# A change to a kernel

A Trainium2 kernel in raw Bass. Each change is traced through the code before it is run; then its result is given, and at the end why.

## The inputs

The reference program's inputs, by name, type and shape:

~~~text
x: float32 [16, 1024, 512]
ctx_1024: float32 [16, 64, 512]
fside_Bx16_0: float32 [16, 16]
L0_xattn_ln1_w: float32 [512]
L0_xattn_ln1_b: float32 [512]
L0_xattn_ln2_w: float32 [512]
L0_xattn_ln2_b: float32 [512]
L0_xattn_Wq: float32 [512, 1024]
L0_xattn_Wkv: float32 [512, 2048]
L0_xattn_Wout: float32 [1024, 512]
L0_ffn_weight: float32 [512, 512]
L0_ffn_aux_weight1: float32 [512, 512]
L0_ffn_aux_weight2: float32 [512, 512]
L0_ffn_bias: float32 [512]
~~~

## The kernel

This version passes the check below. Parts that the changes do not touch are left out, as marked.

~~~python
from contextlib import ExitStack
import numpy as np
import concourse.bass as bass
from concourse import mybir
F32 = mybir.dt.float32
F32R = mybir.dt.float32r
ALU = mybir.AluOpType
ACT = mybir.ActivationFunctionType
AX_X = mybir.AxisListType.X
P = 128
BANK = 512
EPS = 1e-5
B, ROWS, D = 16, 1024, 512
CTX, H, DH = 64, 16, 64
INNER = H * DH
PAIRS = H // 2
DC = D // P
TPB = ROWS // P
T = B * TPB
# ... lines 20 to 29 stand in the diff
            return ctx.enter_context(nc.sbuf_tensor(name, [P, cols], dt))
        def sem(name):
            return ctx.enter_context(nc.semaphore(name))
        M_hi, M_lo = sb("M_hi", DC * INNER, F32R), sb("M_lo", DC * INNER, F32R)
        N_hi, N_lo = sb("N_hi", PAIRS * D, F32R), sb("N_lo", PAIRS * D, F32R)
        Wq_hi, Wq_lo = sb("Wq_hi", PAIRS * D, F32R), sb("Wq_lo", PAIRS * D, F32R)
        Wo_hi, Wo_lo = sb("Wo_hi", PAIRS * D, F32R), sb("Wo_lo", PAIRS * D, F32R)
        W3_hi, W3_lo = sb("W3_hi", DC * D, F32R), sb("W3_lo", DC * D, F32R)
        bd = sb("bd", PAIRS * 2 * P, F32R)
        ku_hi, ku_lo = sb("ku_hi", PAIRS * CTX, F32R), sb("ku_lo", PAIRS * CTX, F32R)
        xT_hi, xT_lo = sb("xT_hi", D, F32R), sb("xT_lo", D, F32R)
        x2T_hi, x2T_lo = sb("x2T_hi", D, F32R), sb("x2T_lo", D, F32R)
        with nc.sbuf_tensor("stage_more", [P, 4 * D], F32) as stage_more:
            pass
        pT_hi, pT_lo = sb("pT_hi", INNER, F32R), sb("pT_lo", INNER, F32R)
        half_ones = [sb(f"half_ones{i}", P, F32R) for i in range(2)]
        ident = sb("ident", P)
        ffn_bias_row = sb("ffn_bias_row", D)
        fs = sb("fs", B * PAIRS)
        F_fac = sb("F_fac", B * PAIRS)
        U_fac = sb("U_fac", B * PAIRS)
# ... lines 51 to 58 stand in the diff
        row_sum = [sb(f"row_sum{i}", H) for i in range(2)]
        row_inv = [sb(f"row_inv{i}", H) for i in range(2)]
        area = sb("area", 15 * D)
        def carve():
            at = [0]
            def take(cols):
                at[0] += cols
                assert at[0] <= 15 * D
                return area[:, at[0] - cols:at[0]]
            return take
        take = carve()
        stage = [take(2 * D) for _ in range(3)]
        ctx_in = [take(D) for _ in range(3)]
        kv_out = [take(D) for _ in range(2)]
        ln1_w_row, ln1_b_row, ln2_w_row, ln2_b_row = (take(D) for _ in range(4))
# ... lines 74 to 89 stand in the diff
        def passes(eng, ps, pairs, wait_lo=None, last=True):
            n = 0
            for sh, _, mh, ml in pairs:
                for mv in (mh, ml):
                    mm = eng.matmul(ps, sh, mv, start=(n == 0), stop=False)
                    n += 1
            if wait_lo:
                wait_lo()
            for k, (_, sl, mh, _) in enumerate(pairs):
                mm = eng.matmul(ps, sl, mh, start=False, stop=(k == len(pairs) - 1))
            return mm
        RING_W = 5
        stage = stage + [stage_more[:, i * 2 * D:(i + 1) * 2 * D] for i in range(2)]
        wk_v = wkv.rearrange("(k p) (s n) -> s k p n", p=P, s=2)
        pairs_of = lambda w: w.rearrange("(g k p) n -> g p k n", p=P, k=2)
        A1, A2, W = pairs_of(aux1T), pairs_of(aux2), pairs_of(ffn_wT)
        WQ, WO = pairs_of(wqT), pairs_of(wout)
# ... lines 107 to 113 left out
        WQ_FIRST = len(chunks)
        chunks += [(WQ[g], Wq_hi, Wq_lo, g * 1024, "w3") for g in range(4)]
        chunks += [(WO[g], Wo_hi, Wo_lo, g * 1024, "k") for g in range(4)]
        CHUNKS = len(chunks)
        turn_bank, prod_ps = banks[0:4], banks[4:8]
        CTX_TILES = B * CTX // P
# ... lines 120 to 134 stand in the diff
            steps += [("kv", n)] + beside.get(n, [])
        kv_where = lambda n: (n // 16, (n // 8) % 2, n % 8)
# ... lines 137 to 142 stand in the diff
            "s_cbn", "s_cag", "s_cv", "s_crs", "s_cz", "s_czw", "s_czb"))
        s_a12, s_w3, s_turn = ([sem(f"{n}{w}") for w in ("", "_hi", "_lo")] for n in ("s_a12", "s_w3", "s_turn"))
        s_kv, s_kvo = sem("s_kv"), sem("s_kvo")
        s_kvst = [sem(f"s_kvst{i}") for i in range(2)]
        def evacuated(step, i):
            if step == "turn":
                cut = lambda y: y.rearrange("p (k r) -> p k r", k=DC)
                return [cut(y[:, :])[:, :, i * P:(i + 1) * P] for y in (N_hi, N_lo)] + [cut(turn_bank[i % 4][:])]
            hi, lo, col = (Wq_hi, Wq_lo, 2048) if step == "a12" else (W3_hi, W3_lo, 0)
            return [y[:, col + i * D:col + (i + 1) * D] for y in (hi, lo)] + [prod_ps[i][:]]
        sems_of = {"a12": s_a12, "w3": s_w3, "turn": s_turn}
        def setup_sp(sp):
            def load_chunk(c):
                at_least(sp, s_slo, c - RING_W + 1)
                dst, src = stage[c % RING_W], chunks[c][0]
                if len(src.shape) == 3:
                    dst = dst.rearrange("p (k n) -> p k n", k=2)
                sp.dma_start(dst, src).then_inc(s_stage[c % RING_W], 16)
            def load_row(row, dst, s):
                sp.dma_start(dst, row.rearrange("(a n) -> a n", a=1).to_broadcast([P, D])).then_inc(s, 16)
# ... lines 163 to 165 left out
            load_row(ln1_w, ln1_w_row, s_ln1)
            load_row(ln1_b, ln1_b_row, s_ln1)
            load_chunk(3)
            sp.dma_start(ident[:], ident_in).then_inc(s_ident, 16)
            for c in range(4, 10):
                load_chunk(c)
            load_row(ln2_w, ln2_w_row, s_rows)
            load_row(ln2_b, ln2_b_row, s_rows)
            load_row(ffn_bias, ffn_bias_row[:], s_rows)
            sp.dma_start(fs[:], fs_cols).then_inc(s_rows, 16)
            for c in range(10, 15):
                load_chunk(c)
            for step, i in steps:
                if step == "split" and 10 <= i and i + RING_W < CHUNKS:
                    load_chunk(i + RING_W)
                if step == "kv":
                    which, half, p = kv_where(i)
                    sp.wait_ge(s_kvo, i + 1)
                    sp.dma_start(kv_scratch[which, p, :, half * 8:half * 8 + 8, :],
                                 kv_out[i % 2].rearrange("p (b j) -> p b j", b=8)).then_inc(s_kvst[i % 2], 16)
                if step == "k0":
                    for q in s_kvst:
                        sp.wait_ge(q, 16 * 8)
                    sp.wait_ge(s_fold, 4)
                    load_k(sp, 0)
                if step == "x0":
# ... lines 192 to 199 stand in the diff
            ctx_t = ctx_rows.rearrange("(n p) d -> n p d", p=P)
            for i in range(3):
                pool.dma_start(ctx_in[i], ctx_t[i]).then_inc(s_ctx[i], 16)
            pool.wait_ge(s_const, 1)
            for step, i in steps:
                if step == "load":
                    pool.wait_ge(s_turn[0], i - 2)
                    pool.dma_start(ctx_in[i % 3], ctx_t[i]).then_inc(s_ctx[i % 3], 16)
                if step == "stats":
                    pool.wait_ge(s_cv, i + 1)
                    at_least(pool, s_cz, i)
                    pool.tensor_tensor(rs1[:], var1[:], minus_half[:], ALU.pow).then_inc(s_crs, 1)
                if step == "norm":
# ... lines 213 to 216 left out
                    pool.tensor_tensor(z, z, ln1_w_row, ALU.mult).then_inc(s_czw, 1)
                    pool.wait_ge(s_czw, i + 1)
                    pool.tensor_tensor(z, z, ln1_b_row, ALU.add).then_inc(s_czb, 1)
                if step == "k0":
                    pool.wait_ge(s_fac, 3)
                    k_prepare_pool(pool, 0)
                    ku_split_lo(pool, 0)
                if step == "x0":
                    pow1(pool, 0)
        def setup_act(act):
# ... lines 227 to 234 stand in the diff
                        act.wait_ge(s_w3[0], 4)
                    if gate == "k":
                        act.wait_ge(s_kv, 16)
                    act.copy(hi[:, col:col + 1024], stage[i % RING_W]).then_inc(s_shi, 1)
                if step in sems_of:
                    made, to_hi, _ = sems_of[step]
                    hi, _, ps = evacuated(step, i)
                    act.wait_ge(made, i + 1)
                    act.copy(hi, ps).then_inc(to_hi, 1)
                if step == "kv":
                    act.wait_ge(s_kv, i + 1)
                    at_least(act, s_kvst[i % 2], 16 * (i // 2))
                    act.copy(kv_out[i % 2], prod_ps[i % 4][:]).then_inc(s_kvo, 1)
                if step == "k0":
                    k_prepare_act(act, 0)
        def setup_dve(dve):
# ... lines 251 to 257 left out
            for step, i in steps:
                if step == "stats":
                    at_least(dve, s_cz, i)
                    dve.wait_ge(s_ctx[i % 3], 16 * (i // 3 + 1))
                    dve.bn_stats(bn1[:], ctx_in[i % 3]).then_inc(s_cbn, 1)
                    dve.wait_ge(s_cbn, i + 1)
                    dve.bn_aggr(mv1[:], bn1[:]).then_inc(s_cag, 1)
                    dve.wait_ge(s_cag, i + 1)
                    dve.tensor_scalar(var1[:], mv1[:, 1:2], EPS, None, ALU.add).then_inc(s_cv, 1)
                if step == "norm":
                    dve.wait_ge(s_crs, i + 1)
                    dve.tensor_scalar(ctx_in[i % 3], ctx_in[i % 3], mv1[:, 0:1], rs1[:, 0:1],
                                      ALU.subtract, ALU.mult).then_inc(s_cz, 1)
                if step == "split":
                    _, hi, lo, col, _ = chunks[i]
                    src = stage[i % RING_W]
                    dve.wait_ge(s_shi, i + 1)
                    dve.tensor_tensor(lo[:, col:col + 1024], src, hi[:, col:col + 1024].bitcast(F32),
                                      ALU.subtract).then_inc(s_slo, 1)
                if step in sems_of:
                    _, to_hi, to_lo = sems_of[step]
                    hi, lo, ps = evacuated(step, i)
                    dve.wait_ge(to_hi, i + 1)
                    dve.tensor_tensor(lo, ps, hi.bitcast(F32), ALU.subtract).then_inc(to_lo, 1)
                if step == "fold":
                    c = WQ_FIRST + i
                    src = stage[c % RING_W]
# ... lines 285 to 287 left out
                    dve.wait_ge(s_stage[c % RING_W], 16 * (c // RING_W + 1))
                    for k in range(2):
                        at_least(dve, s_bq, 2 * i + k)
                        dve.scalar_tensor_tensor(out=ctx_in[2], in0=src[:, k * D:(k + 1) * D], scalar=1.0,
                                                 in1=ln2_b_row, op0=ALU.mult, op1=ALU.mult,
                                                 accum_out=bq[:, 2 * i + k:2 * i + k + 1]).then_inc(s_bq, 1)
# ... lines 294 to 299 stand in the diff
                    v = lambda a: a[:].rearrange("p (b q) -> p b q", q=PAIRS)
                    dve.tensor_tensor(v(U_fac), v(F_fac), bq[:].unsqueeze(1).to_broadcast([P, B, PAIRS]),
                                      ALU.mult).then_inc(s_fac, 1)
                    dve.wait_ge(s_fac, 2)
                    dve.scalar_tensor_tensor(out=U_fac[:], in0=fs[:], scalar=SCALE, in1=U_fac[:],
                                             op0=ALU.mult, op1=ALU.add).then_inc(s_fac, 1)
                if step == "k0":
# ... lines 307 to 313 stand in the diff
                    ks = (2 * i, 2 * i + 1)
                    st = lambda y, k: y[:, k * D + m * P:k * D + (m + 1) * P]
                    mo = lambda y, k: y[:, k * D:(k + 1) * D]
                    pe.wait_ge(s_shi, 2 * i + 2)
                    for m in range(4):
# ... lines 319 to 327 left out
                if step == "w3":
# ... lines 329 to 331 left out
                    st = lambda y, k: y[:, 2048 + k * D + i * P:2048 + k * D + (i + 1) * P]
                    mo = lambda y, k: y[:, 2048 + k * D:2048 + (k + 1) * D]
                    passes(pe, prod_ps[i][:], [(st(M_hi, k), st(M_lo, k), mo(Wq_hi, k), mo(Wq_lo, k))
                                               for k in range(DC)]).then_inc(s_w3[0], 1)
                if step == "turn":
                    if i == 0:
                        pe.wait_ge(s_ident, 16)
                    at_least(pe, s_turn[2], i - 3)
                    pe.wait_ge(s_czb, i + 1)
                    for k in range(DC):
                        tr = pe.transpose(turn_bank[i % 4][:, k * P:(k + 1) * P], ctx_in[i % 3][:, k * P:(k + 1) * P], ident[:])
                    tr.then_inc(s_turn[0], 1)
                if step == "kv":
# ... lines 345 to 347 left out
                    if i == 16:
                        pe.wait_ge(s_slo, WQ_FIRST)
# ... lines 350 to 353 left out
                    else:
                        pe.wait_ge(s_kvo, i - 3)
                    w = (M_hi, M_lo) if which else (Wo_hi, Wo_lo)
                    st = lambda y, k: y[:, k * INNER + p * P:k * INNER + (p + 1) * P]
                    mo = lambda y, k: y[:, k * 1024 + half * BANK:k * 1024 + (half + 1) * BANK]
                    passes(pe, prod_ps[i % 4][:], [(st(w[0], k), st(w[1], k), mo(N_hi, k), mo(N_lo, k))
                                                   for k in range(DC)]).then_inc(s_kv, 1)
        two = lambda name: [sem(f"{name}{i}") for i in range(2)]
# ... lines 362 to 370 stand in the diff
        s_pT, s_pTh, s_pTl = two("s_pT"), two("s_pTh"), two("s_pTl")
        s_o, s_x2, s_f, s_fb, s_th, s_y = (sem(n) for n in ("s_o", "s_x2", "s_f", "s_fb", "s_th", "s_y"))
        s_m, s_mh, s_mr, s_mq, s_mlg, s_mlv = (sem(n) for n in ("s_m", "s_mh", "s_mr", "s_mq", "s_mlg", "s_mlv"))
        s_n, s_nh, s_nl = sem("s_n"), sem("s_nh"), sem("s_nl")
        s_bi, s_bs = two("s_bi"), sem("s_bs")
        s_ku, s_ks, s_kuh, s_kh, s_kp = (sem(n) for n in ("s_ku", "s_ks", "s_kuh", "s_kh", "s_kp"))
        s_kul = sem("s_kul")
        s_vh, s_vp = sem("s_vh"), sem("s_vp")
        heads = lambda a: a.rearrange("p (h j) -> p h j", j=CTX)
        half_of = lambda a, q: a[:, q * BANK:(q + 1) * BANK]
# ... lines 381 to 385 left out
            return bd[:, (2 * p + part) * P:(2 * p + part + n) * P]
        def dense(y, half):
            return y[half * DH:(half + 1) * DH, :].rearrange("p (q j) -> p q j", j=CTX)
        def of_batch(y, b):
            return y[:, bass.ds(b * PAIRS, PAIRS)].unsqueeze(2).to_broadcast([P, PAIRS, CTX])
# ... lines 391 to 396 stand in the diff
            src = kv_scratch[which].rearrange("q p b j -> b p q j")[bass.ds(b, 1)].rearrange("o p q j -> (o p) q j")
            sp.dma_start(kvf.rearrange("p (q j) -> p q j", j=CTX), src).then_inc(s, 16)
        def load_k(sp, b):
            at_least(sp, s_vp, b)
            load_kv(sp, 0, b, s_kin)
        def load_v(sp, b):
            sp.wait_ge(s_kp, b + 1)
            load_kv(sp, 1, b, s_vin)
        def k_prepare_pool(pool, b):
            pool.wait_ge(s_kin, 16 * b + 16)
            q = lambda a: a.rearrange("p (q j) -> p q j", j=CTX)
            pool.tensor_tensor(q(kus), q(kvf), of_batch(U_fac, b), ALU.mult).then_inc(s_ku, 1)
            pool.wait_ge(s_ku, b + 1)
            pool.tensor_tensor(q(kvf), q(kvf), of_batch(F_fac, b), ALU.mult).then_inc(s_ks, 1)
        def ku_split_lo(pool, b):
            pool.wait_ge(s_kuh, b + 1)
            pool.tensor_tensor(ku_lo[:], kus, ku_hi[:].bitcast(F32), ALU.subtract).then_inc(s_kul, 1)
        def diag_lo(dve, s_hi, s_done, b):
            dve.wait_ge(s_hi, b + 1)
            for half in range(2):
                last = dve.tensor_tensor(diag(1, half), dense(kvf, half), diag(0, half).bitcast(F32), ALU.subtract)
            last.then_inc(s_done, 1)
        def k_prepare_act(act, b):
            at_least(act, s_bi[1], b)
            act.wait_ge(s_ku, b + 1)
            act.copy(ku_hi[:], kus).then_inc(s_kuh, 1)
            at_least(act, s_n, 8 * b)
            act.wait_ge(s_ks, b + 1)
            for half in range(2):
                last = act.copy(diag(0, half), dense(kvf, half))
            last.then_inc(s_kh, 1)
        def v_prepare_act(act, b):
            act.wait_ge(s_vin, 16 * b + 16)
            act.wait_ge(s_m, 16 * b + 16)
            for half in range(2):
                last = act.copy(diag(0, half), dense(kvf, half))
# ... lines 433 to 447 left out
        def fold_m_pe(pe, b8, cs, free=lambda c: None):
            for c in cs:
# ... lines 450 to 456 left out
                for i in range(2):
                    p = 2 * g + i
                    st = lambda y: y[:, p * D + dc * P:p * D + (dc + 1) * P]
# ... lines 460 to 463 left out
        def bias_pe(pe, b8):
            pe.wait_ge(s_kul, b8 // 8 + 1)
            for half in range(2):
                pe.matmul(bias_ps[half][:], half_ones[half][:], ku_hi[:], start=True, stop=False)
                pe.matmul(bias_ps[half][:], half_ones[half][:], ku_lo[:], start=False, stop=True).then_inc(s_bi[half], 1)
        def m_act(act, b8, cs):
            for c in cs:
                act.wait_ge(s_m, 2 * b8 + c + 1)
                if c % 2 == 0:
# ... lines 473 to 475 left out
                    act.copy(in_pairs(m_cross[k % 2]), m_ps(c, 1)).then_inc(s_mq, 1)
                act.copy(m_part(M_hi, c), m_ps(c, 0)).then_inc(s_mh, 1)
        def m_dve(dve, b8, cs):
            for c in cs:
# ... lines 480 to 486 left out
                dve.tensor_tensor(rest, m_ps(c, 0), m_part(M_hi, c, F32), ALU.subtract).then_inc(s_mr, 1)
                if c % 2:
                    dve.wait_ge(s_mr, 2 * b8 + c + 1)
                    dve.tensor_tensor(m_part(M_lo, c), m_ps(c, 1), rest, ALU.add).then_inc(s_mlv, 1)
        def m_pool(pool, b8, ks):
            for k in ks:
                pool.wait_ge(s_mr, 2 * b8 + 2 * k + 1)
                pool.wait_ge(s_mq, b8 + k + 1)
                pool.tensor_tensor(m_part(M_lo, 2 * k), in_pairs(m_rest_g[k % 2]), in_pairs(m_cross[k % 2]),
                                   ALU.add).then_inc(s_mlg, 1)
        def fold_n_pe(pe, b8, ps, free):
            pe.wait_ge(s_vp, b8 // 8 + 1)
            for p in ps:
# ... lines 500 to 503 left out
                mo = lambda y: y[:, p * D:(p + 1) * D]
                passes(pe, fold_ps[p % 4][:], [(bd_cols(p, 0), bd_cols(p, 1), mo(Wo_hi), mo(Wo_lo))]).then_inc(s_n, 1)
        def fold_hi(act, b8, cs, produced, done, dst):
            for c in cs:
                act.wait_ge(produced, b8 + c + 1)
                act.copy(dst(c), fold_ps[c % 4][:]).then_inc(done, 1)
        def fold_lo(dve, b8, cs, produced, done, hi, lo):
            for c in cs:
                dve.wait_ge(produced, b8 + c + 1)
                dve.tensor_tensor(lo(c), fold_ps[c % 4][:], hi(c).bitcast(F32), ALU.subtract).then_inc(done, 1)
        def bias_copy(dve, b8):
            for half in range(2):
                dve.wait_ge(s_bi[half], b8 // 8 + 1)
                last = dve.tensor_copy(bias.rearrange("p (q s j) -> p q s j", s=2, j=CTX)[:, :, half, :],
                                       bias_ps[half][:].rearrange("p (q j) -> p q j", j=CTX))
# ... lines 519 to 531 stand in the diff
                tr = pe.transpose(ps[:, k * P:(k + 1) * P], src[:, k * P:(k + 1) * P], ident[:])
# ... lines 533 to 559 stand in the diff
                        attn=not known or 1 <= t <= T, chain=not known or t >= 2,
                        fold_m=m == 7 and (not known or t + 1 < T), fold_n=m == 0 and (not known or t < T),
                        more=not known or t + TPB < T)
        def ended(t, m):
            back = [2]
            if isinstance(t, int):
                back = [] if t < 2 or t == T else [2] if t < T else [3, 2]
            return [(t - k, (m - k) % RING) for k in back]
        def slot_sp(sp, t, m):
            has = parts(t, m)
            if has["more"] and m == 2:
                load_k(sp, (t + 6) // 8)
            if has["chain"]:
                sp.wait_ge(s_y, t - 1)
# ... lines 574 to 579 stand in the diff
        def slot_pe(pe, t, m):
            has = parts(t, m)
            first = isinstance(t, int) and t == 0
            attn_first = isinstance(t, int) and t == T
            if has["scores"]:
                pe.wait_ge(s_xTh, t + 1)
                for q in range(2):
                    if m == 0:
                        pe.wait_ge(s_mlg, t + 4 * q + 4)
                        pe.wait_ge(s_mlv, t + 4 * q + 4)
                        m_bank_read(pe, t, 12 + q)
                    if m == 1:
                        pe.wait_ge(s_nl, t + 4 + q)
                    at_least(pe, s_sb[q], t)
                    mo = lambda y, k: y[:, k * INNER + q * BANK:k * INNER + (q + 1) * BANK]
# ... lines 595 to 604 stand in the diff
                st = lambda y, k: y[:, k * P:(k + 1) * P]
                mo = lambda y, k: y[:, k * D:(k + 1) * D]
                def before_lo():
                    if has["fold_m"]:
                        fold_m_pe(pe, t + 1, (0, 1), lambda c: pe.wait_ge(s_sb[c], t + 1))
                    pe.wait_ge(s_x2Tl, t - 1)
# ... lines 611 to 617 stand in the diff
            if has["attn"]:
                if m == 1:
                    pe.wait_ge(s_nl, t + 7)
                for q in range(2):
                    pe.wait_ge(s_p[q], t)
                    at_least(pe, s_pTl[q], t - 1)
                    turn(pe, pT_ps[q], half_of(S[(m - 1) % 2], q), s_pT[q])
            if has["chain"] and not attn_first:
                chain()
            if has["attn"]:
# ... lines 628 to 634 stand in the diff
                              lambda c: pe.wait_ge(s_pTl[c - 2], t))
                    if quarter == 0:
                        pe.wait_ge(s_bs, t // 8 + 1)
                if has["attn"]:
                    q, ks = quarter // 2, (2 * quarter, 2 * quarter + 1)
                    pe.wait_ge(s_pTh[q], t)
                    for k in ks:
                        for mv in (N_hi, N_lo):
                            pe.matmul(O_ps[:], pT_hi[:, k * P:(k + 1) * P], n_cols(mv, k),
                                      start=(k == 0 and mv is N_hi), stop=False)
                    pe.wait_ge(s_pTl[q], t)
                    for k in ks:
# ... lines 647 to 658 stand in the diff
            first = isinstance(t, int) and t == 0
            attn_first = isinstance(t, int) and t == T
            def exp(q):
                act.wait_ge(s_sub[q], t + 1)
                s = half_of(S[m % 2], q)
                act.activation(s, s, ACT.Exp).then_inc(s_ex[q], 1)
            def x2T_hi_part():
                act.wait_ge(s_x2T, t - 1)
                at_least(act, s_f, t - 2)
                act.copy(x2T_hi[:], x2T_ps[:]).then_inc(s_x2Th, 1)
            if has["chain"] and not attn_first:
                x2T_hi_part()
            if has["attn"]:
                at_least(act, s_o, t - 1)
                for q in range(2):
                    act.wait_ge(s_pT[q], t)
                    act.copy(half_of(pT_hi, q), pT_ps[q][:]).then_inc(s_pTh[q], 1)
            if has["chain"] and attn_first:
                x2T_hi_part()
            if has["scores"]:
                exp(0)
                if first:
                    fold_hi(act, t, range(4), s_n, s_nh, N_fold[2])
                exp(1)
            if has["fold_n"] and not first:
                v_prepare_act(act, t // 8)
            if has["more"] and m == 4:
                k_prepare_act(act, (t + 4) // 8)
            if has["fold_m"]:
                m_act(act, t + 1, range(10))
            for u, _ in ended(t, m):
                act.wait_ge(s_fb, u + 1)
                act.activation(hid, hid, ACT.Tanh).then_inc(s_th, 1)
# ... lines 692 to 698 stand in the diff
                fold_hi(act, t, range(4 * first, 8), s_n, s_nh, N_fold[2])
        def slot_dve(dve, t, m):
            has = parts(t, m)
            first = isinstance(t, int) and t == 0
            r2 = (m - 2) % RING
            attn_first = isinstance(t, int) and t == T
            def x2T_lo_part():
                dve.wait_ge(s_x2Th, t - 1)
                at_least(dve, s_f, t - 2)
                dve.tensor_tensor(x2T_lo[:], x2T_ps[:], x2T_hi[:].bitcast(F32), ALU.subtract).then_inc(s_x2Tl, 1)
            def pT_lo_part():
                at_least(dve, s_o, t - 1)
                for q in range(2):
                    dve.wait_ge(s_pTh[q], t)
                    dve.tensor_tensor(half_of(pT_lo, q), pT_ps[q][:], half_of(pT_hi, q).bitcast(F32),
                                      ALU.subtract).then_inc(s_pTl[q], 1)
# ... lines 715 to 728 stand in the diff
                                  ALU.max).then_inc(s_mx[q], 1)
            if has["chain"]:
                dve.wait_ge(s_o, t - 1)
                dve.tensor_tensor(xr[r2], O_ps[:], xr[r2], ALU.add).then_inc(s_x2, 1)
# ... lines 733 to 748 stand in the diff
                read_scores(1)
            for u, _ in ended(t, m)[:-1]:
                add_bias(u)
            if has["chain"] and not attn_first:
# ... lines 753 to 763 stand in the diff
                x2T_lo_part()
            if has["fold_n"] and not first:
# ... lines 766 to 772 stand in the diff
                m_dve(dve, t + 1, range(2))
            if has["scores"]:
                for q in range(2):
                    hs = slice(q * H2, (q + 1) * H2)
                    dve.wait_ge(s_ex[q], t + 1)
                    dve.tensor_reduce(row_sum[m % 2][:, hs], heads(half_of(S[m % 2], q)), AX_X, ALU.add).then_inc(s_sum[q], 1)
                    if has["fold_m"]:
                        m_dve(dve, t + 1, range(2 + 2 * q, 4 + 2 * q))
                    dve.wait_ge(s_sum[q], t + 1)
                    dve.reciprocal(row_inv[m % 2][:, hs], row_sum[m % 2][:, hs]).then_inc(s_inv[q], 1)
            for u, _ in ended(t, m)[-1:]:
                add_bias(u)
            if has["more"] and m == 4:
                diag_lo(dve, s_kh, s_kp, (t + 4) // 8)
# ... lines 787 to 793 stand in the diff
                fold_lo(dve, t, range(8), *N_fold)
        def slot_pool(pool, t, m):
            has = parts(t, m)
            def by_head(q, row, op, s_wait, s_done):
                s = heads(half_of(S[m % 2], q))
                pool.wait_ge(s_wait[q], t + 1)
                pool.tensor_tensor(s, s, row[m % 2][:, q * H2:(q + 1) * H2].unsqueeze(2).to_broadcast([P, H2, CTX]),
# ... lines 801 to 807 stand in the diff
            if has["following"]:
                pow1(pool, t + 1)
            if has["scores"]:
                by_head(1, row_max, ALU.subtract, s_mx, s_sub)
            if has["fold_m"]:
                m_pool(pool, t + 1, range(1))
            if has["scores"]:
                by_head(0, row_inv, ALU.mult, s_inv, s_p)
            if has["fold_m"]:
                m_pool(pool, t + 1, range(1, 3))
            if has["scores"]:
                by_head(1, row_inv, ALU.mult, s_inv, s_p)
            if has["fold_m"]:
                m_pool(pool, t + 1, range(3, 5))
            for u, r2 in ended(t, m):
                pool.wait_ge(s_th, u + 1)
                pool.tensor_tensor(xr[r2], xr[r2], hid, ALU.add).then_inc(s_y, 1)
            if has["fold_m"]:
# ... lines 826 to 830 left out
        def run(eng, slot):
# ... lines 832 to 836 left out
            for t in range(T - 6, T + 2):
                slot(eng, t, t % TPB)
        with nc.Block() as block:
            @block.sync
            def _(sp):
                setup_sp(sp)
                run(sp, slot_sp)
                for r in range(RING):
                    sp.wait_ge(s_xout[r], 16 * (T // RING))
# ... lines 846 to 870 stand in the diff
                run(dve, slot_dve)
            @block.gpsimd
            def _(pool):
                setup_pool(pool)
                m_pool(pool, 0, range(8))
                run(pool, slot_pool)
def kernel(x, ctx_1024, fside_Bx16_0, L0_xattn_ln1_w, L0_xattn_ln1_b, L0_xattn_ln2_w, L0_xattn_ln2_b,
           L0_xattn_Wq, L0_xattn_Wkv, L0_xattn_Wout, L0_ffn_weight, L0_ffn_aux_weight1, L0_ffn_aux_weight2,
           L0_ffn_bias):
    import concourse.bacc as bacc
    from concourse.bass_utils import run_bass_kernel_spmd
    fs_cols = np.ascontiguousarray(
        np.repeat(np.asarray(fside_Bx16_0).reshape(B, PAIRS, 2).transpose(2, 0, 1).reshape(2, 1, B * PAIRS), P // 2, axis=1)
# ... lines 884 to 889 stand in the diff
        "ln2_w": np.ascontiguousarray(L0_xattn_ln2_w), "ln2_b": np.ascontiguousarray(L0_xattn_ln2_b),
        "wqT": np.ascontiguousarray(np.asarray(L0_xattn_Wq).T),
        "wkv": np.ascontiguousarray(L0_xattn_Wkv), "wout": np.ascontiguousarray(L0_xattn_Wout),
        "ffn_wT": np.ascontiguousarray(np.asarray(L0_ffn_weight).T),
        "aux1T": np.ascontiguousarray(np.asarray(L0_ffn_aux_weight1).T),
        "aux2": np.ascontiguousarray(L0_ffn_aux_weight2),
        "ffn_bias": np.ascontiguousarray(L0_ffn_bias),
        "ident_in": np.eye(P, dtype=np.float32),
# ... lines 898 to 901 left out
    out = nc.dram_tensor("y_dram", (B, ROWS, D), F32, kind="ExternalOutput").ap()
    build(nc, *args, out)
    r = run_bass_kernel_spmd(nc, [{f"{name}_dram": a for name, a in arrays.items()}], core_ids=[0])
    return r.results[0]["y_dram"]
~~~

## The check

Each version is built for the chip and then run in the instruction-level simulator with its race detector on. The run must end, and the outputs must be finite and agree with the reference within bounds. A version can fail by a data race, a semaphore race, a deadlock, NaN or inf, wrong values, a read of memory that it has not written, or a refusal by the build. The simulator fills memory that was never written with NaN and refuses most reads of bytes that still belong to an earlier tile.

## Change 1, to the kernel above

~~~diff
--- before.py
+++ after.py
@@ -20,10 +20,11 @@
 RING = 4
 SCALE = DH ** -0.5
 assert DH == CTX == P // 2 and D == BANK and INNER == 2 * BANK and TPB == 8 and TPB % RING == 0
-def build(nc, x, ctx_rows, fs_cols, ln1_w, ln1_b, ln2_w, ln2_b, wqT, wkv, wout, ffn_wT, aux1T, aux2,
+def build(nc, x, x_turned, ctx_rows, fs_cols, ln1_w, ln1_b, ln2_w, ln2_b, wqT, wkv, wout, ffn_wT, aux1T, aux2,
           ffn_bias, ident_in, out):
     kv_scratch = nc.dram_tensor("kv_scratch", (2, PAIRS, P, B, CTX), F32, kind="Internal").ap()
     x_t = x.rearrange("b (n p) d -> (b n) p d", p=P)
+    xT_t = x_turned
     out_t = out.rearrange("b (n p) d -> (b n) p d", p=P)
     with ExitStack() as ctx:
         def sb(name, cols, dt=F32):
@@ -51,8 +52,8 @@
         bq = sb("bq", PAIRS)
         minus_half = sb("minus_half", 1)
         zero_col = sb("zero_col", 1)
-        bn1, bn2 = sb("bn1", 6), sb("bn2", 6)
-        mv1, mv2 = sb("mv1", 2), sb("mv2", 2)
+        bn1, bn2, bn_w = sb("bn1", 6), sb("bn2", 6), sb("bn_w", 6)
+        mv1, mv2, mv_w = sb("mv1", 2), sb("mv2", 2), sb("mv_w", 2)
         var1, var2 = sb("var1", 1), sb("var2", 1)
         rs1, rs2 = sb("rs1", 1), sb("rs2", 1)
         row_max = [sb(f"row_max{i}", H) for i in range(2)]
@@ -74,16 +75,17 @@
         take = carve()
         xr = [take(D) for _ in range(RING)]
         S = [take(INNER) for _ in range(2)]
-        xn, x2n, hid = take(D), take(D), take(D)
+        xT = [take(D) for _ in range(2)]
+        hid = take(D)
         bias = take(INNER)
         kvf, kus = take(PAIRS * CTX), take(PAIRS * CTX)
         m_rest_v, m_cross, m_rest_g = ([y[:, i * 2 * P:(i + 1) * 2 * P] for i in range(2)]
                                        for y in (kus, S[0][:, 0:BANK], S[0][:, BANK:INNER]))
         banks = [ctx.enter_context(nc.psum_tensor(f"bank{i}", [P, BANK], F32)) for i in range(8)]
         S_ps, pT_ps = banks[0:2], banks[2:4]
-        xT_ps, x2T_ps, O_ps, F_ps = banks[4:8]
+        spare_ps, x2T_ps, O_ps, F_ps = banks[4:8]
         fold_ps = S_ps + pT_ps
-        bias_ps = (O_ps, xT_ps)
+        bias_ps = (O_ps, spare_ps)
         def at_least(eng, s, n):
             if not isinstance(n, int) or n > 0:
                 eng.wait_ge(s, n)
@@ -120,15 +122,15 @@
         pe_steps = [("mix", 0), ("mix", 1), ("turn", 0), ("turn", 1), ("w3", 0), ("w3", 1), ("turn", 2),
                     ("w3", 2), ("turn", 3), ("w3", 3)]
         steps = [("split", 0), ("split", 1), ("stats", 0), ("norm", 0), ("split", 2), ("split", 3), ("stats", 1),
-                 ("norm", 1), ("split", 4), ("split", 5), ("a12", 0), ("a12", 1), ("stats", 2), ("a12", 2), ("a12", 3),
+                 ("norm", 1), ("center", 4), ("split", 4), ("center", 5), ("split", 5), ("a12", 0), ("a12", 1), ("stats", 2), ("a12", 2), ("a12", 3),
                  ("turn", 0), ("load", 3), ("norm", 2), ("turn", 1), ("load", 4), ("split", 6), ("split", 7),
                  ("stats", 3), ("norm", 3), ("w3", 0), ("split", 8), ("stats", 4), ("w3", 1), ("norm", 4), ("split", 9),
                  ("turn", 2), ("load", 5),
                  ("w3", 2), ("turn", 3), ("load", 6), ("w3", 3), ("stats", 5), ("norm", 5)]
         beside = {0: [("turn", 4), ("load", 7), ("stats", 6), ("norm", 6)], 1: [("split", 10)], 2: [("stats", 7), ("norm", 7), ("split", 11)],
                   3: [("turn", 5)], 4: [("split", 12)], 5: [("turn", 6)], 6: [("turn", 7)],
-                  7: [("split", 13), ("fold", 0)], 15: [("factors", 0)], 22: [("k0", 0)], 27: [("x0", 0)]}
-        beside |= {8 + 2 * g: [("split", WQ_FIRST + g)] + [("fold", g + 1)] * (g < 3) for g in range(4)}
+                  7: [("split", 13), ("fold", 0), ("center", 14)], 15: [("factors", 0)], 22: [("k0", 0)], 27: [("x0", 0)]}
+        beside |= {8 + 2 * g: [("split", WQ_FIRST + g)] + [("fold", g + 1), ("center", WQ_FIRST + g + 1)] * (g < 3) for g in range(4)}
         beside |= {17 + g: [("split", WQ_FIRST + 4 + g)] for g in range(4)}
         for n in range(4 * PAIRS):
             pe_steps += [("kv", n)] + {0: [("turn", 4)], 2: [("turn", 5)], 4: [("turn", 6)], 5: [("turn", 7)]}.get(n, [])
@@ -137,6 +139,8 @@
         s_const, s_ones, s_ident, s_ln1, s_rows = (sem(n) for n in ("s_const", "s_ones", "s_ident", "s_ln1", "s_rows"))
         s_stage = [sem(f"s_stage{i}") for i in range(RING_W)]
         s_ctx = [sem(f"s_ctx{i}") for i in range(3)]
+        CENTERED = {c: n for n, c in enumerate((4, 5, *range(WQ_FIRST, WQ_FIRST + 4)))}
+        s_wbn, s_wag, s_wc = sem("s_wbn"), sem("s_wag"), sem("s_wc")
         s_bq, s_fold, s_fac = sem("s_bq"), sem("s_fold"), sem("s_fac")
         s_shi, s_slo = sem("s_shi"), sem("s_slo")
         s_cbn, s_cag, s_cv, s_crs, s_cz, s_czw, s_czb = (sem(n) for n in (
@@ -192,8 +196,11 @@
                     sp.wait_ge(s_slo, CHUNKS)
                     load_x(sp, 0, 0)
                     load_x(sp, 1, 1)
+                    sp.wait_ge(s_bq, 2 * 4)
+                    load_xT(sp, 0, 0)
             for q in s_kvst:
                 sp.wait_ge(q, 16 * 16)
+            load_xT(sp, 1, 1)
             load_v(sp, 0)
         def setup_pool(pool):
             pool.memset(minus_half[:], -0.5).then_inc(s_const, 1)
@@ -227,8 +234,8 @@
             for step, i in steps:
                 if step == "split":
                     _, hi, _, col, gate = chunks[i]
-                    if WQ_FIRST <= i < WQ_FIRST + 4:
-                        act.wait_ge(s_fold, i - WQ_FIRST + 1)
+                    if i in CENTERED:
+                        act.wait_ge(s_wc, 2 * CENTERED[i] + 2)
                     else:
                         act.wait_ge(s_stage[i % RING_W], 16 * (i // RING_W + 1))
                     if gate == "w3":
@@ -294,6 +301,19 @@
                     dve.wait_ge(s_bq, 2 * i + 2)
                     v = src.rearrange("p (k n) -> p k n", k=2)
                     dve.tensor_tensor(v, v, ln2_w_row.unsqueeze(1).to_broadcast([P, 2, D]), ALU.mult).then_inc(s_fold, 1)
+                if step == "center":
+                    dve.wait_ge(s_stage[i % RING_W], 16 * (i // RING_W + 1))
+                    if i >= WQ_FIRST:
+                        dve.wait_ge(s_fold, i - WQ_FIRST + 1)
+                    for k in range(2):
+                        n = 2 * CENTERED[i] + k
+                        row = stage[i % RING_W][:, k * D:(k + 1) * D]
+                        at_least(dve, s_wc, n)
+                        dve.bn_stats(bn_w[:], row).then_inc(s_wbn, 1)
+                        dve.wait_ge(s_wbn, n + 1)
+                        dve.bn_aggr(mv_w[:], bn_w[:]).then_inc(s_wag, 1)
+                        dve.wait_ge(s_wag, n + 1)
+                        dve.tensor_scalar(row, row, mv_w[:, 0:1], None, ALU.subtract).then_inc(s_wc, 1)
                 if step == "factors":
                     dve.tensor_scalar(F_fac[:], fs[:], SCALE, SCALE, ALU.mult, ALU.add).then_inc(s_fac, 1)
                     dve.wait_ge(s_fac, 1)
@@ -307,7 +327,6 @@
                     diag_lo(dve, s_kh, s_kp, 0)
                 if step == "x0":
                     ln1_stats(dve, 0, 0)
-                    ln1_apply(dve, 0, 0)
         def setup_pe(pe):
             for step, i in pe_steps:
                 if step == "mix":
@@ -362,9 +381,10 @@
         s_xin = [sem(f"s_xin{i}") for i in range(RING)]
         s_xout = [sem(f"s_xout{i}") for i in range(RING)]
         s_kin, s_vin = sem("s_kin"), sem("s_vin")
-        s_bn1, s_ag1, s_var1, s_rs1, s_xn = (sem(n) for n in ("s_bn1", "s_ag1", "s_var1", "s_rs1", "s_xn"))
-        s_bn2, s_ag2, s_var2, s_rs2, s_x2n = (sem(n) for n in ("s_bn2", "s_ag2", "s_var2", "s_rs2", "s_x2n"))
-        s_xT, s_xTh, s_xTl = sem("s_xT"), sem("s_xTh"), sem("s_xTl")
+        s_bn1, s_ag1, s_var1, s_rs1 = (sem(n) for n in ("s_bn1", "s_ag1", "s_var1", "s_rs1"))
+        s_bn2, s_ag2, s_var2, s_rs2 = (sem(n) for n in ("s_bn2", "s_ag2", "s_var2", "s_rs2"))
+        s_xT = two("s_xT")
+        s_xTh, s_xTl = sem("s_xTh"), sem("s_xTl")
         s_x2T, s_x2Th, s_x2Tl = sem("s_x2T"), sem("s_x2Th"), sem("s_x2Tl")
         s_sc, s_sb, s_mx, s_sub, s_ex = two("s_sc"), two("s_sb"), two("s_mx"), two("s_sub"), two("s_ex")
         s_sum, s_inv, s_p = two("s_sum"), two("s_inv"), two("s_p")
@@ -391,6 +411,9 @@
         def load_x(sp, u, r):
             at_least(sp, s_xout[r], 4 * (u - r) if not isinstance(u, int) else 16 * (u // RING))
             sp.dma_start(xr[r], x_t[bass.ds(u, 1), :, :].rearrange("o p d -> (o p) d")).then_inc(s_xin[r], 16)
+        def load_xT(sp, u, r):
+            at_least(sp, s_xTl, u - 1)
+            sp.dma_start(xT[r], xT_t[bass.ds(u, 1), :, :].rearrange("o p c -> (o p) c")).then_inc(s_xT[r], 16)
         def x_loaded(eng, u, r):
             eng.wait_ge(s_xin[r], 4 * (u - r) + 16)
         def load_kv(sp, which, b, s):
@@ -519,13 +542,14 @@
             last.then_inc(s_bs, 1)
         n_cols = lambda y, c: y[:, c * D:(c + 1) * D]
         N_fold = (s_nh, s_nl, lambda c: n_cols(N_hi, c), lambda c: n_cols(N_lo, c))
-        def layernorm_stats(dve, src, bn, mv, var, s_bn_, s_ag_, s_var_, u, mul, add, between=None):
+        def layernorm_stats(dve, src, bn, mv, var, s_bn_, s_ag_, s_var_, s_rs_, u, mul, add, between=None):
             dve.bn_stats(bn[:], src).then_inc(s_bn_, 1)
             dve.wait_ge(s_bn_, u + 1)
             if between:
                 between()
             dve.bn_aggr(mv[:], bn[:]).then_inc(s_ag_, 1)
             dve.wait_ge(s_ag_, u + 1)
+            at_least(dve, s_rs_, u)
             dve.tensor_scalar(var[:], mv[:, 1:2], mul, add, ALU.mult, ALU.add).then_inc(s_var_, 1)
         def turn(pe, ps, src, s):
             for k in range(4):
@@ -533,27 +557,20 @@
             tr.then_inc(s, 1)
         def ln1_stats(dve, u, r, between=None):
             x_loaded(dve, u, r)
-            layernorm_stats(dve, xr[r], bn1, mv1, var1, s_bn1, s_ag1, s_var1, u, 1.0 + EPS,
+            layernorm_stats(dve, xr[r], bn1, mv1, var1, s_bn1, s_ag1, s_var1, s_rs1, u, 1.0 + EPS,
                             EPS * EPS, between)
-        def ln1_apply(dve, u, r):
-            dve.wait_ge(s_rs1, u + 1)
-            at_least(dve, s_xT, u)
-            dve.tensor_scalar(xn, xr[r], mv1[:, 0:1], rs1[:, 0:1], ALU.subtract, ALU.mult).then_inc(s_xn, 1)
         def pow1(pool, u):
             pool.wait_ge(s_var1, u + 1)
-            at_least(pool, s_xn, u)
+            at_least(pool, s_sb[1], u)
             pool.tensor_tensor(rs1[:], var1[:], minus_half[:], ALU.pow).then_inc(s_rs1, 1)
-        def turn_xn(pe, u):
-            pe.wait_ge(s_xn, u + 1)
-            turn(pe, xT_ps, xn, s_xT)
-        def xT_split_hi(act, u):
-            act.wait_ge(s_xT, u + 1)
+        def xT_split_hi(act, u, r):
+            act.wait_ge(s_xT[r], 8 * (u - r) + 16)
             at_least(act, s_sc[1], u)
-            act.copy(xT_hi[:], xT_ps[:]).then_inc(s_xTh, 1)
-        def xT_split_lo(dve, u):
+            act.copy(xT_hi[:], xT[r]).then_inc(s_xTh, 1)
+        def xT_split_lo(dve, u, r):
             dve.wait_ge(s_xTh, u + 1)
             at_least(dve, s_sc[1], u)
-            dve.tensor_tensor(xT_lo[:], xT_ps[:], xT_hi[:].bitcast(F32), ALU.subtract).then_inc(s_xTl, 1)
+            dve.tensor_tensor(xT_lo[:], xT[r], xT_hi[:].bitcast(F32), ALU.subtract).then_inc(s_xTl, 1)
         def parts(t, m):
             known = isinstance(t, int)
             return dict(scores=not known or t < T, following=not known or t + 1 < T,
@@ -574,6 +591,7 @@
                 r = (m - 2) % RING
                 sp.dma_start(out_t[bass.ds(t - 2, 1), :, :].rearrange("o p d -> (o p) d"), xr[r]).then_inc(s_xout[r], 16)
             if not isinstance(t, int) or t + 2 < T:
+                load_xT(sp, t + 2, m % 2)
                 load_x(sp, t + 2, (m + 2) % RING)
             if has["more"] and m == 5:
                 load_v(sp, (t + 3) // 8)
@@ -595,10 +613,10 @@
                     st = lambda y, k: y[:, k * P:(k + 1) * P]
                     passes(pe, S_ps[q][:], [(st(xT_hi, k), st(xT_lo, k), mo(M_hi, k), mo(M_lo, k)) for k in range(DC)],
                            (lambda: pe.wait_ge(s_xTl, t + 1)) if q == 0 else None).then_inc(s_sc[q], 1)
-            def turn_x2n():
-                pe.wait_ge(s_x2n, t - 1)
+            def turn_x2():
+                pe.wait_ge(s_x2, t - 1)
                 at_least(pe, s_x2Tl, t - 2)
-                turn(pe, x2T_ps, x2n, s_x2T)
+                turn(pe, x2T_ps, xr[(m - 2) % RING], s_x2T)
             def chain():
                 pe.wait_ge(s_x2Th, t - 1)
                 at_least(pe, s_fb, t - 2)
@@ -611,7 +629,7 @@
                 passes(pe, F_ps[:], [(st(x2T_hi, k), st(x2T_lo, k), mo(W3_hi, k), mo(W3_lo, k)) for k in range(DC)],
                        before_lo).then_inc(s_f, 1)
             if has["chain"] and not attn_first:
-                turn_x2n()
+                turn_x2()
             if has["fold_m"]:
                 pe.wait_ge(s_x2, t - 1)
                 bias_pe(pe, t + 1)
@@ -628,7 +646,6 @@
                 at_least(pe, s_x2, t - 1)
             if first:
                 fold_n_pe(pe, t, range(4), lambda c: pe.wait_ge(s_sb[c], t + 1) if c < 2 else None)
-                turn_xn(pe, t + 1)
             for quarter in range(4):
                 if has["fold_m"]:
                     fold_m_pe(pe, t + 1, ((2, 3, 4), (5, 6, 7), (8, 9, 10, 11), (12, 13, 14, 15))[quarter],
@@ -647,12 +664,10 @@
                         mm = pe.matmul(O_ps[:], pT_lo[:, k * P:(k + 1) * P], n_cols(N_hi, k), start=False, stop=(k == 7))
                     if quarter == 3:
                         mm.then_inc(s_o, 1)
-                if quarter == (2 if has["fold_m"] else 1) and has["following"] and not first:
-                    turn_xn(pe, t + 1)
             if has["fold_n"]:
                 fold_n_pe(pe, t, range(4 * first, 8), lambda c: pe.wait_ge(s_sb[c], t + 1) if c < 2 else None)
             if has["chain"] and attn_first:
-                turn_x2n()
+                turn_x2()
                 chain()
         def slot_act(act, t, m):
             has = parts(t, m)
@@ -692,7 +707,7 @@
             if has["fold_m"]:
                 m_act(act, t + 1, range(10, 12))
             if has["following"]:
-                xT_split_hi(act, t + 1)
+                xT_split_hi(act, t + 1, (m + 1) % 2)
             if has["fold_m"]:
                 m_act(act, t + 1, range(12, 16))
             if has["fold_n"]:
@@ -715,14 +730,18 @@
             def add_bias(u):
                 dve.wait_ge(s_f, u + 1)
                 at_least(dve, s_y, u)
-                dve.tensor_tensor(hid, F_ps[:], ffn_bias_row[:], ALU.add).then_inc(s_fb, 1)
+                dve.wait_ge(s_rs2, u + 1)
+                dve.scalar_tensor_tensor(out=hid, in0=F_ps[:], scalar=rs2[:, 0:1], in1=ffn_bias_row[:],
+                                         op0=ALU.mult, op1=ALU.add).then_inc(s_fb, 1)
             def read_scores(q):
                 dve.wait_ge(s_sc[q], t + 1)
                 at_least(dve, s_pT[q], t - 1)
                 if m == 0 and q == 0:
                     dve.wait_ge(s_bs, t // 8 + 1)
                     dve.wait_ge(s_mlg, t + 8)
-                dve.tensor_tensor(half_of(S[m % 2], q), S_ps[q][:], half_of(bias, q), ALU.add).then_inc(s_sb[q], 1)
+                dve.wait_ge(s_rs1, t + 1)
+                dve.scalar_tensor_tensor(out=half_of(S[m % 2], q), in0=S_ps[q][:], scalar=rs1[:, 0:1],
+                                         in1=half_of(bias, q), op0=ALU.mult, op1=ALU.add).then_inc(s_sb[q], 1)
             def maximum(q):
                 dve.wait_ge(s_sb[q], t + 1)
                 dve.tensor_reduce(row_max[m % 2][:, q * H2:(q + 1) * H2], heads(half_of(S[m % 2], q)), AX_X,
@@ -733,16 +752,12 @@
                 if attn_first:
                     pT_lo_part()
                 dve.wait_ge(s_x2, t - 1)
-                layernorm_stats(dve, xr[r2], bn2, mv2, var2, s_bn2, s_ag2, s_var2, t - 2, 1.0, EPS,
+                layernorm_stats(dve, xr[r2], bn2, mv2, var2, s_bn2, s_ag2, s_var2, s_rs2, t - 2, 1.0, EPS,
                                 (lambda: read_scores(0)) if has["scores"] else None)
             elif has["scores"]:
                 read_scores(0)
             if has["scores"]:
                 maximum(0)
-            if has["chain"]:
-                dve.wait_ge(s_rs2, t - 1)
-                at_least(dve, s_x2T, t - 2)
-                dve.tensor_scalar(x2n, xr[r2], mv2[:, 0:1], rs2[:, 0:1], ALU.subtract, ALU.mult).then_inc(s_x2n, 1)
             if has["following"]:
                 ln1_stats(dve, t + 1, (m + 1) % RING, lambda: read_scores(1))
             elif has["scores"]:
@@ -753,11 +768,8 @@
                 x2T_lo_part()
             if first:
                 fold_lo(dve, t, range(2), *N_fold)
-                ln1_apply(dve, t + 1, (m + 1) % RING)
             if has["scores"]:
                 maximum(1)
-            if has["following"] and not first:
-                ln1_apply(dve, t + 1, (m + 1) % RING)
             if has["attn"] and not attn_first:
                 pT_lo_part()
             if has["chain"] and attn_first:
@@ -766,7 +778,7 @@
                 diag_lo(dve, s_vh, s_vp, t // 8)
             if has["fold_n"] and first:
                 fold_lo(dve, t, range(2, 4), *N_fold)
-                xT_split_lo(dve, t + 1)
+                xT_split_lo(dve, t + 1, (m + 1) % 2)
                 fold_lo(dve, t, range(4, 8), *N_fold)
             if has["fold_m"]:
                 bias_copy(dve, t + 1)
@@ -787,7 +799,7 @@
             if has["fold_m"]:
                 m_dve(dve, t + 1, range(6, 12))
             if has["following"] and not first:
-                xT_split_lo(dve, t + 1)
+                xT_split_lo(dve, t + 1, (m + 1) % 2)
             if has["fold_m"]:
                 m_dve(dve, t + 1, range(12, 16))
             if has["fold_n"] and not first:
@@ -801,7 +813,7 @@
                                    op).then_inc(s_done[q], 1)
             if has["chain"]:
                 pool.wait_ge(s_var2, t - 1)
-                at_least(pool, s_x2n, t - 2)
+                at_least(pool, s_fb, t - 2)
                 pool.tensor_tensor(rs2[:], var2[:], minus_half[:], ALU.pow).then_inc(s_rs2, 1)
             if has["scores"]:
                 by_head(0, row_max, ALU.subtract, s_mx, s_sub)
@@ -846,25 +858,22 @@
             @block.tensor
             def _(pe):
                 setup_pe(pe)
-                pe.wait_ge(s_kvo, 4 * PAIRS - 3)
-                turn_xn(pe, 0)
                 pe.wait_ge(s_slo, CHUNKS)
                 fold_m_pe(pe, 0, range(16))
                 pe.wait_ge(s_kvo, 4 * PAIRS)
-                pe.wait_ge(s_xTl, 1)
                 bias_pe(pe, 0)
                 run(pe, slot_pe)
             @block.scalar
             def _(act):
                 setup_act(act)
-                xT_split_hi(act, 0)
+                xT_split_hi(act, 0, 0)
                 m_act(act, 0, range(16))
                 v_prepare_act(act, 0)
                 run(act, slot_act)
             @block.vector
             def _(dve):
                 setup_dve(dve)
-                xT_split_lo(dve, 0)
+                xT_split_lo(dve, 0, 0)
                 m_dve(dve, 0, range(16))
                 bias_copy(dve, 0)
                 diag_lo(dve, s_vh, s_vp, 0)
@@ -884,6 +893,7 @@
         .reshape(P, B * PAIRS))
     arrays = {
         "x": np.ascontiguousarray(x),
+        "x_turned": np.ascontiguousarray(np.asarray(x).reshape(T, P, DC, P).transpose(0, 3, 2, 1).reshape(T, P, D)),
         "ctx_rows": np.ascontiguousarray(np.asarray(ctx_1024).reshape(B * CTX, D)),
         "fs_cols": fs_cols,
         "ln1_w": np.ascontiguousarray(L0_xattn_ln1_w), "ln1_b": np.ascontiguousarray(L0_xattn_ln1_b),
~~~

### Trace

1. The hunks, in order.
- Signature: `x_turned`, view `xT_t`.
- `bn_w`, `mv_w`: 8 new fp32 columns.
- `xn, x2n` give way to `xT[0..1]`. `xT_ps` (bank 4) becomes `spare_ps`.
- `center` steps for chunks 4, 5, 14..17, with `CENTERED` and `s_wbn`, `s_wag`, `s_wc`.
- SP loads `xT` tiles 0 and 1 in setup.
- ACT `split` of centred chunks waits on `s_wc`.
- DVE gets the `center` body; setup loses `ln1_apply`.
- Semaphores: `s_xn`, `s_x2n` go and `s_xT` becomes a pair.
- `load_xT`; `layernorm_stats` gains a wait; `pow1` gains an `s_sb[1]` wait; `turn_xn` goes; splits read `xT[r]`.
- Slots: `load_xT(t + 2)`, `turn_x2` on `xr`, `rs2` in `add_bias`, `rs1` in `read_scores`, an `s_fb` wait on Pool.
- PE setup loses the `s_kvo` 29 and `s_xTl` waits; the host array `x_turned` is added.

2. Space. The cramped total is worth adding.
- M, N, Wq, Wo: 4 * 8192 = 32768 columns. W3 4096, bd 2048, ku 1024, xT 1024, x2T 1024, pT 2048 make 44032.
- half_ones 256, ident 128, bias row 512, three factor tiles 384, area 7680 make 52992. `stage_more` is released, and its 2048 columns are taken again by pT.
- Small tiles before: 8+1+1+12+4+2+2+96 = 126. After: 134. The total is 53126 columns, 212504 bytes.

The Trainium skill gives about 208 KiB usable, 212992 bytes. Rounding the twelve tiny tiles to 32 bytes adds 264 and still fits. The area itself: 4D + 4D + 2D + D + 2D + 2D = 15D, as asserted.

3. Is centring the right algebra? A `WQ` row holds one inner index with D features along the free dim, so subtracting the row mean makes each M column sum to zero over features. Then `rs1 * (x @ M) + bias` equals the normalised form. `bq` is taken in `fold` before centring, which `dve.wait_ge(s_fold, i - WQ_FIRST + 1)` ensures. For W3, the `w3` step contracts the rows in M's columns from 2048, and the moved index is the free column. The chunk list is left out, but if chunks 4 and 5 are `W`, as the step layout suggests, row centring is again over x2's features.

4. Centre order. `n` runs 0..11 in step order: 4, 5, 14, 15, 16, 17. ACT waits `2 * CENTERED[i] + 2`, which is 2 for chunk 4, 6 for chunk 14, 12 for chunk 17. Chunk 14 sits in slot 4 and needs `s_stage[4]` at 48; its load needs `s_slo` at 10, reached by split 9. Chunk 15 is loaded at SP's split 10. Center 15 follows fold 1, in slot 0. No cycle. `at_least(dve, s_wc, n)` orders the reuse of `bn_w` and `mv_w`. Closed.

5. `xT` buffers over setup memory. `xT[0]` is 8D..9D, which was `ctx_in[2]`, written as scratch by `fold`. `sp.wait_ge(s_bq, 2 * 4)` covers all eight writes, and SP has passed `s_kvo` 28, behind the last transpose. `xT[1]` is 9D..10D, which was `kv_out[0]`; the load follows `sp.wait_ge(q, 16 * 16)`. Closed.

6. `xT` in the loop. Tile 0 waits 16 on `s_xT[0]`, tile 2 waits 32, tile 3 waits 32 on `s_xT[1]`, tile 63's partner count is the same formula. Loading u waits `s_xTl` at u - 1, so tile u - 2 has been read by both ACT and DVE. Only one load per semaphore is in flight. The host layout `transpose(0, 3, 2, 1)` gives column k*128+row on partition d, which matches the old transpose output.

7. `rs1`. `pow1(t+1)` waits `s_sb[1] >= t+1`, behind the last reader of tile t. In slot t, DVE issues `read_scores(1)` before `bn_aggr` and `var1`, so Pool's wait has no cycle. `read_scores` waits `s_rs1 >= t+1`, set one slot earlier (slot 0: set in setup). Writing `var1` waits `s_rs1 >= u`. Closed.

8. `rs2` at the end, T = 128. Slot 128 has no `ended` tiles, so tile 126 is finished in slot 129. There Pool waits `s_fb >= 127` before writing tile 127's `rs2`; DVE writes `var2`, then runs `add_bias(126)` on the old `rs2`, which releases Pool, then `add_bias(127)` waits `s_rs2 >= 128`. No cycle and no overwritten read. Transposing `xr` waits `s_x2`, and Pool's in-place add comes behind tanh, `s_fb`, `s_f` and so behind the transpose.

9. Operands. `scalar_tensor_tensor` has one PSUM tensor, one SBUF tensor and an SBUF column: legal, since the Trainium skill limits VectorE to one PSUM tensor input and does not count pointer scalars. All start at partition 0.

10. Waits lost with the removed setup blocks. Old `ln1_apply(dve, 0, 0)` held `dve.wait_ge(s_rs1, u + 1)`. Pool raises `s_rs1` in `pow1(pool, 0)` after `ku_split_lo(pool, 0)`, and the Pool queue is in order. So DVE in setup used to stand behind Pool's read of `kus`. Who overwrites `kus`? `m_rest_v` is cut from `kus`, and `m_dve(dve, 0, range(16))` writes a rest there, evidently at odd `c`, where DVE itself adds `rest`.

11. Does another path order that pair now?
- DVE at `k0` waits `s_kh`, from ACT behind `s_ku` and `s_ks`. `ku_split_lo` starts after `s_kuh` and raises only `s_kul`; nothing ACT does waits on it.
- `xT_split_lo(0)` waits `s_xTh`, now from an SP load and ACT, no longer from Pool.
- `ln1_stats(0)` takes no `s_rs1` wait because u is 0.
- PE's `s_kul` wait is in `bias_pe`, which comes after `fold_m_pe(pe, 0, range(16))`.
- `m_pool(pool, 0, ...)` follows `ku_split_lo`, but its first increment needs `s_mr` 1; the write at c = 1 shows no wait on it.

In the later slots `bias_copy(dve, t + 1)` precedes `m_dve`, so `s_bi` carries `s_kul`. In setup `bias_copy(dve, 0)` comes after `m_dve`, so that cover is missing exactly there.

12. The interior waits of `m_dve` and `fold_m_pe` are left out; a wait on `s_kul` there would close the pair. On the printed lines, Pool's read of `kus` and DVE's first write to it have no order. In time Pool would normally be long done, so values would hold, but a race detector goes by ordering.

13. Other dropped waits. The `s_kvo` 29 and `s_xTl` 1 waits guarded bank 4 for the old transpose; `bias_pe` still waits `s_kvo` 32 before banks 4 and 6. Later bias folds find the previous `spare_ps` reader done through `s_x2`. Closed.

14. Weighing. Algebra, counts, space and both `rs` handovers hold. The one open place is `kus` in setup: Pool's `ku_lo` subtraction against DVE's `m_rest_v` write, whose ordering went with `ln1_apply`. The forecast is a data race there, with real doubt because of the hidden waits.

Verdict before the run: it fails with a data race (chance of passing: 45 in 100).

### Result

The version passed the check.

## Why change 1 passed

A near version failed with a data race:

~~~text
RaceCondition: Single-core race (core 0)
WRITE(var2) without proper synchronization with prior op READ(var2) which is Pool instruction #1107, but this WRITE is only synchronized with Pool instructions through #1105.
Prior Instruction I-5238 :  PL TensorTensor wait:S[s_fb]>=126 out=[dt.float32@rs2_set:[[1, 128], [1, 1]]] in=[dt.float32@var2_set:[[1, 128], [1, 1]], dt.float32@minus_half_set:[[1, 128], [1, 1]]] op=AluOpType.pow  update:S[s_rs2]++1
[cut]
~~~

From that version to this one:

~~~diff
--- before.py
+++ after.py
@@ -543,5 +543,5 @@
         n_cols = lambda y, c: y[:, c * D:(c + 1) * D]
         N_fold = (s_nh, s_nl, lambda c: n_cols(N_hi, c), lambda c: n_cols(N_lo, c))
-        def layernorm_stats(dve, src, bn, mv, var, s_bn_, s_ag_, s_var_, u, mul, add, between=None):
+        def layernorm_stats(dve, src, bn, mv, var, s_bn_, s_ag_, s_var_, s_rs_, u, mul, add, between=None):
             dve.bn_stats(bn[:], src).then_inc(s_bn_, 1)
             dve.wait_ge(s_bn_, u + 1)
@@ -550,4 +550,5 @@
             dve.bn_aggr(mv[:], bn[:]).then_inc(s_ag_, 1)
             dve.wait_ge(s_ag_, u + 1)
+            at_least(dve, s_rs_, u)
             dve.tensor_scalar(var[:], mv[:, 1:2], mul, add, ALU.mult, ALU.add).then_inc(s_var_, 1)
         def turn(pe, ps, src, s):
@@ -557,5 +558,5 @@
         def ln1_stats(dve, u, r, between=None):
             x_loaded(dve, u, r)
-            layernorm_stats(dve, xr[r], bn1, mv1, var1, s_bn1, s_ag1, s_var1, u, 1.0 + EPS,
+            layernorm_stats(dve, xr[r], bn1, mv1, var1, s_bn1, s_ag1, s_var1, s_rs1, u, 1.0 + EPS,
                             EPS * EPS, between)
         def pow1(pool, u):
@@ -752,5 +753,5 @@
                     pT_lo_part()
                 dve.wait_ge(s_x2, t - 1)
-                layernorm_stats(dve, xr[r2], bn2, mv2, var2, s_bn2, s_ag2, s_var2, t - 2, 1.0, EPS,
+                layernorm_stats(dve, xr[r2], bn2, mv2, var2, s_bn2, s_ag2, s_var2, s_rs2, t - 2, 1.0, EPS,
                                 (lambda: read_scores(0)) if has["scores"] else None)
             elif has["scores"]:
~~~

The fragile place is `var2` in the drain. The old kernel's `dve.wait_ge(s_rs2, t - 1)` before the x2n step also kept DVE behind Pool's read of `var2`; change 1 removes it. In most slots `add_bias(t - 2)` waits on `s_rs2` at t - 1, so the next slot's `var2` write is still covered. `ended` returns `[]` at t == T, so slot 128 has no such wait, and in slot 129 `add_bias(126)` comes after `layernorm_stats`.

The near version's message fits exactly. Its Pool read waits `S[s_fb]>=126`, and `at_least(pool, s_fb, t - 2)` gives that only at t = 128. The message cut here does not print the writing instruction, but the only write of `var2` in the printed code after that read is slot 129's, for tile 127.

The cure is `at_least(dve, s_rs_, u)` with `s_rs2` passed in. In slot 129, u is 127, and the 127th `s_rs2` increment is that same Pool read's. No cycle arises: the read needs `s_var2` 127, raised by DVE earlier in slot 128, and `s_fb` 126, raised by `add_bias(125)` in slot 127.

The deciding rule comes from the message: a write needs synchronization with a prior read on another engine. The Trainium skill likewise says engines synchronize only through semaphores. The pass itself settles nothing about the chip.

The trace in hindsight. Step 8 reached the right slots but missed the hazard. It wrote "DVE writes `var2`, then runs `add_bias(126)` on the old `rs2`" and closed with "no overwritten read", having checked only `rs2`. Pool's read of `var2` in slot 128 was not followed, and `at_least(dve, s_rs_, u)` was not cited for it, though the conclusion holds for `var2` only through that line. Step 7 quoted the same wait only for `var1`. Printed `ended`, with `[]` at T, shows why the line is needed.

Steps 10 to 14 turned a removed wait into a forecast. That `ln1_apply` had ordered the `kus` pair was sound. Step 10's "evidently at odd `c`" agrees with the printed `if c % 2:` branch. But steps 11 and 14 went from "shows no wait on it", said of a function whose opening lines are left out, to a forecast race, and so treated an ordering not established as an ordering absent. The race detector reported nothing there, so the race was not borne out; which line orders that pair is not shown by the run. Step 12 named the doubt, and step 14 still ranked it first. The `kus` code stands in this passing version.

The space sum in step 2 recounts correctly.

To carry over. When a removed step held the only per-slot wait on another engine's read, check the buffer's next write in the drain slots too, where the wait that replaces it may be skipped or come after the write.
